# A change to a kernel

A Trainium2 kernel in raw Bass for eight cores. Each change is traced through the code before it is run; then its result is given, and at the end why.

## The inputs

From the reference program:

~~~python
kernel_name = 'mk_decoder_postln_d2_seqx_r4_b2f7f0'
~~~

The reference program's inputs, by name, type and shape, before any split over the cores:

~~~text
x: float32 [2, 1024, 256]
ctx_1024: float32 [2, 77, 256]
fside_1x16xSxS2_0: float32 [1, 16, 1024, 77]
mask_Bx1xSxS2_ik1: int32 [2, 1, 1024, 77]
L0_attn_gamma_h: float32 [256]
L0_attn_wq_h: float32 [256, 512]
L0_attn_wkv_h: float32 [256, 1024]
L0_attn_wo_h: float32 [512, 256]
L0_attn_ln_g: float32 [256]
L0_attn_ln_b: float32 [256]
L0_attn_wqkv_l: float32 [256, 1536]
L0_attn_wo_l: float32 [512, 256]
L0_attn_rt_q: float32 [256]
L0_attn_rt_kv: float32 [256]
L0_xattn_Wq: float32 [256, 256]
L0_xattn_bq: float32 [256]
L0_xattn_Wk: float32 [256, 256]
L0_xattn_bk: float32 [256]
L0_xattn_Wv: float32 [256, 256]
L0_xattn_bv: float32 [256]
L0_xattn_Wo: float32 [256, 256]
L0_ffn_fast_b: float32 [16, 16]
L0_ffn_w_fc: float32 [1024, 256]
L0_ffn_w_proj: float32 [256, 1024]
L0_ffn_u: float32 [1024, 16]
L0_ffn_v: float32 [16, 256]
L0_ffn_gate: float32 []
L1_attn_qkv_w: float32 [768, 256]
L1_attn_temperature: float32 [16, 1, 1]
L1_attn_proj_w: float32 [256, 256]
L1_attn_proj_b: float32 [256]
L1_xattn_w_out: float32 [256, 256]
L1_ffn_v_first: float32 [4, 512, 256]
L1_ffn_capital_shares: float32 [3]
L1_ffn_ln1_w: float32 [256]
L1_ffn_ln1_b: float32 [256]
L1_ffn_ln2_w: float32 [256]
L1_ffn_ln2_b: float32 [256]
L1_ffn_Wr: float32 [256, 256]
L1_ffn_Wv: float32 [256, 256]
L1_ffn_Wo: float32 [256, 256]
L1_ffn_Ws: float32 [256, 256]
L1_ffn_K_rwkv: float32 [2, 256, 1024]
L1_ffn_V_rwkv: float32 [2, 1024, 256]
L1_ffn_conf_rwkv: float32 [2, 256]
L1_ffn_W1: float32 [256, 256]
L1_ffn_W2: float32 [256, 256]
L1_ffn_W3: float32 [256, 256]
L1_ffn_conf_trans: float32 [256]
L1_ffn_w_diff: float32 [256]
L1_ffn_W_aff: float32 [256, 3]
L1_ffn_W_bridge: float32 [256, 256]
~~~

## The kernel

This version passes the check below. Parts that the changes do not touch are left out, as marked.

~~~python
from contextlib import ExitStack
import concourse.bass as bass
from concourse import mybir
F32 = mybir.dt.float32
FR = mybir.dt.float32r
BF16 = mybir.dt.bfloat16
I32 = mybir.dt.int32
ALU = mybir.AluOpType
ACT = mybir.ActivationFunctionType
AXX = mybir.AxisListType.X
P = 128
B, N, D = 2, 1024, 256
T = N // P
U = T // 2
DC = D // P
NC = 512
NH = N // NC
CORES = 8
CPB = CORES // B
NO = N // CPB
TO = NO // P
# ... lines 22 to 26 left out
KEYS = 256
H, DK = 16, 16
WIN = 64
S2 = 77
HG = 4
HID = 1024
HT = HID // P
# ... lines 34 to 44 left out
EXPERT = ("Wr", "Wv", "Wo", "Ws", "W1", "W2", "W3")
NEG = -1.0e30
EPS = 1.0e-5
FIRST_CONSTS = 4
# ... lines 49 to 54 stand in the diff
    def bank(self, k):
        return self.banks[k % len(self.banks)]
def decoder(nc, a, out):
    ctx = ExitStack()
    with ctx:
        def sb(name, cols, dt=F32, parts=P):
# ... lines 61 to 63 left out
        X = sb("X", [T, D])
        with ExitStack() as space:
            OHT = space.enter_context(nc.sbuf_tensor("OHT", [P, NSEL // P, N], FR))
        XN = sb("XN", [T, D])
        XT = sb("XT", [2, DC, NP], FR)
        XO = sb("XO", [TO, D])
        XOT = sb("XOT", [DC, NO])
# ... lines 71 to 78 left out
        ident = sb("ident", [P])
# ... lines 80 to 88 left out
        cols = sb("cols", [32])
# ... lines 90 to 94 left out
        nhalf = sb("nhalf", [32])
        warmed = sb("warmed", [3])
        st = sb("st", [T, 6])
        mv = sb("mv", [T, 2])
        ve = sb("ve", [T])
        rstd = sb("rstd", [T])
# ... lines 101 to 111 left out
        lg = sb("lg", [TO, 8])
        bids = sb("bids", [TO, 3])
        win = sb("win", [TO, 3])
        cc = sb("cc", [TO, 3])
        dd = sb("dd", [TO, 3])
        def overlay(name, off, cols):
            with ExitStack() as space:
                if off:
                    space.enter_context(nc.sbuf_tensor(f"before_{name}", [P, off], F32))
                return space.enter_context(nc.sbuf_tensor(name, [P] + list(cols), FR))
# ... lines 122 to 130 left out
        wqkvP = overlay("wqkvP", 7168, [2, DC, 3 * 512])
        W2P = overlay("W2P", 22016, [HT, D])
        W1P = overlay("W1P", 24064, [DC, HID])
        uW = overlay("uW", 18944, [HT, LRK])
        uS = overlay("uS", 19712, [HID])
# ... lines 136 to 143 stand in the diff
        xoS = overlay("xoS", 28672, [2, DC, NO])
        wkv1P = overlay("wkv1P", 24576, [2, DC, 2 * D])
        R = sb("R", [34816])
        def r(off, *dims, parts=P):
            n = 1
            for d in dims:
                n *= d
            v = R[0:parts, off:off + n]
            if len(dims) == 2:
                return v.rearrange("p (a b) -> p a b", a=dims[0])
            if len(dims) == 3:
                return v.rearrange("p (a b c) -> p a b c", a=dims[0], b=dims[1])
            if len(dims) == 4:
                return v.rearrange("p (a b c d) -> p a b c d", a=dims[0], b=dims[1], c=dims[2])
            return v
# ... lines 159 to 196 left out
        KT = r(0, HG, N)
        QT = r(4096, HG, NO)
        KQ = XN[:].rearrange("p t d -> p (t d)").rearrange("p (s h c) -> p s h c", s=4, h=H)
        V32 = r(16384, T, H, 32)
        Pb = r(20480, PB_SLOTS, 2, 2, NO)
        OTp = r(26624, HG, NO)
        OS = r(28672, NO)
        RC = r(29184, NO)
# ... lines 205 to 207 left out
        kblk1 = r(10656, DC, 8, S2)
        vpad1 = r(30208, H, 32, parts=S2)
# ... lines 210 to 222 stand in the diff
        ST = r(10240, DC, NO)
        TT = r(11264, DC, NO)
        SS2 = r(33792, DC, NO)
        hx = r(30720, 4, NC)
        sqx = r(32768, 2, NC)
        krwH = XT[:].rearrange("p i c n -> p (i c n)")[:, 0:2 * DC * HID].rearrange("p (x c n) -> p x c n", x=2, c=DC)
        PS = ctx.enter_context(nc.psum_tensor("PS", [P, 8, 512], F32))
# ... lines 230 to 232 left out
        A = ring("act_bank", [bk[i] for i in (0, 1, 2, 3)])
        V = ring("dve_bank", [bk[i] for i in (4, 5, 6, 7)])
# ... lines 235 to 241 left out
        R1 = ring("den_bank", [bk[7]])
        PJ = ring("proj_bank", [PS[:, 4:6, 0:D]])
# ... lines 244 to 253 left out
        ld_krw, ld_vrw = sem("ld_krw"), sem("ld_vrw")
        krw_high, krw_split = sem("krw_high"), sem("krw_split")
        vrw_high, vrw_split = sem("vrw_high"), sem("vrw_split")
        xos_high, xos_split = sem("xos_high"), sem("xos_split")
        st_out = sem("st_out")
# ... lines 259 to 282 left out
        ve_ready = sem("ve_ready")
        rstd_ready = sem("rstd_ready")
        xn_ready = sem("xn_ready")
# ... lines 286 to 299 left out
        sq_ready = sem("sq_ready")
# ... lines 301 to 303 left out
        ot_ready = sem("ot_ready")
# ... lines 305 to 309 left out
        lg_ready = sem("lg_ready")
        conf_ready = sem("conf_ready")
        x2_ready = sem("x2_ready")
        own_ready = sem("own_ready")
        tt_ready = sem("tt_ready")
# ... lines 315 to 318 left out
        marks = {}
# ... lines 320 to 336 left out
            def job(self, q):
                return self.n.get(q.name, 0)
            def bank(self, q):
                return q.bank(self.job(q) - 1)
            def take(self, q):
                self.n[q.name] = self.job(q) + 1
                return self.job(q)
            def claim(self, q):
                self.n[q.name] = self.job(q) + 1
                return self.job(q) > len(q.banks)
            def space(self, q):
                return self.job(q) - len(q.banks)
            def total(self, q, k=None):
                return self.job(q) if k is None else k
# ... lines 351 to 353 left out
        def _(pe):
# ... lines 355 to 358 left out
            def accumulate(dst, pairs, first=True, last=True):
                for i, (lhsT, rhs) in enumerate(pairs):
                    ins = mm(dst, lhsT, rhs, start=(first and i == 0), stop=(last and i == len(pairs) - 1))
                return ins
            def split3(wide, moving):
                return [(wide(0), moving(0)), (wide(0), moving(1)), (wide(1), moving(0))]
            def spin(n, s):
                for _ in range(n):
                    mm(s, zeros[:, 0:P], zeros[:], start=True, stop=True)
            def turn(u, src, q=V, spins=0):
# ... lines 369 to 373 left out
                pe.wait_ge(xn_ready, xn[0])
                for c in range(DC):
                    for j in range(2):
                        ins = pe.transpose(s[:, 256 * c + P * j:256 * c + P * j + P],
                                           src[:, 2 * u + j, P * c:P * c + P], ident[:])
                ins.then_inc(q.full, 1)
# ... lines 380 to 396 stand in the diff
                return XT[:, i, c, PAD + P * t:PAD + P * t + P]
            def xh(i, c, n):
                return XT[:, i, c, PAD + NC * n:PAD + NC * n + NC]
            def project(w, rhs):
                return [pair for c in range(DC) for pair in split3(lambda i: w(i, c), lambda i: rhs(i, c))]
            def mark(name, q):
                marks.setdefault(name, []).append(g.job(q))
            def routes(k):
                for n in range(NH):
                    if g.claim(V):
                        pe.wait_ge(V.free, g.space(V))
                    accumulate(g.bank(V), [(rtb[:, k, c], xT0[:, c, NC * n:NC * n + NC]) for c in range(DC)]).then_inc(V.full, 1)
# ... lines 409 to 425 left out
            for n in range(NH):
                pe.wait_ge(xt_ready, U // NH * (n + 1))
# ... lines 428 to 495 left out
            def scores(k):
# ... lines 497 to 500 left out
                for j in range(2):
# ... lines 502 to 507 left out
                    for w in range(2):
                        q = P * i + WIN * w
                        lo = WIN if (i, w) == (0, 0) else WIN * w
                        hi = KEYS - WIN if (i, w) == (T - 1, 1) else WIN * w + 3 * WIN
# ... lines 512 to 758 left out
            def split_T(i):
# ... lines 760 to 768 left out
                src = KQ[:, i % 2 if i < T else 2 + i - T].rearrange("p h c -> p (h c)")
# ... lines 770 to 804 left out
            def self_scores(i):
                hg, kt = i // (T // 2), 2 * (i % (T // 2))
# ... lines 807 to 818 left out
            def self_out(i):
                hg, kt = i // (T // 2), 2 * (i % (T // 2))
# ... lines 821 to 831 left out
            def spread(i):
                pe.wait_ge(O1.free, g.total(O1, i + 1))
                if g.claim(R1):
# ... lines 835 to 846 stand in the diff
                if i < groups:
                    self_scores(i)
# ... lines 849 to 852 left out
            assert 2 * groups % len(S1.banks) == 2
            g.claim(PJ)
            pe.wait_ge(S1.free, 2 * groups - 2)
            project_groups(0, 1)
            spread(HG - 1)
# ... lines 858 to 868 stand in the diff
                            pe.wait_ge(V.free, g.space(V))
                        s = g.bank(V)
                        mm(s[:, 0:4 * S2], xo(m, t), kblk1[:, m, 4 * hh:4 * hh + 4].rearrange("p h k -> p (h k)"),
# ... lines 872 to 908 left out
            turn_sums(0)
            cross_probs(1, 1)
# ... lines 911 to 924 stand in the diff
                if g.claim(q):
                    pe.wait_ge(q.free, g.space(q))
                s = g.bank(q)
                if spins:
                    spin(spins, s)
                    pe.wait_ge(A.free, turned_own)
                for m in range(DC):
                    ins = accumulate(s[:, NO * m:NO * m + NO], [(w7[:, w, c, P * m:P * m + P], src(c)) for c in range(DC)])
# ... lines 933 to 941 stand in the diff
                pe.wait_ge(A.free, g.space(A))
# ... lines 943 to 965 stand in the diff
            ins.then_inc(V.full, 1)
            wide(V, W1, own)
            pe.wait_ge(krw_split, 1)
            pe.wait_ge(xos_split, 1)
            for x in range(2):
                for i in range(HT // 2):
# ... lines 972 to 974 left out
                    for j in range(2):
                        m = 2 * i + j
                        ins = accumulate(s[:, NO * j:NO * j + NO], project(
# ... lines 978 to 994 stand in the diff
            s = g.bank(V)
# ... lines 996 to 1002 stand in the diff
        def _(sp):
            g = Eng(sp)
            for u in range(U):
                sp.dma_start(X[:, 2 * u:2 * u + 2], a["x"][256 * u:256 * u + 256, :].rearrange("(t p) d -> p t d", p=P)).then_inc(ld_x[u], 16)
            sp.dma_start(xT0, a["xT"].rearrange("(c p) n -> p c n", p=P)).then_inc(ld_xT, 16)
            for j in range(3):
                cut_j = slice(512 * j, 512 * j + 512)
                sp.dma_start(wqkv[:, :, cut_j], a["wqkv_l"][:, cut_j].rearrange("(c p) n -> p c n", p=P)).then_inc(ld_wqkv[j], 16)
            sp.dma_start(ctxT[:], a["ctxT"].rearrange("(c p) n -> p c n", p=P)).then_inc(ld_ctx, 16)
            sp.dma_start(ctxV[:], a["ctx"]).then_inc(ld_ctx, 16)
# ... lines 1013 to 1023 left out
            ):
                sp.dma_start(dst, src).then_inc(ld_once, 16)
            sp.dma_start(W1T, a["w_fcT"].rearrange("(c p) n -> p c n", p=P)).then_inc(ld_fc, 16)
            sp.dma_start(W2T, a["w_projT"].rearrange("(c p) n -> p c n", p=P)).then_inc(ld_proj, 16)
            sp.wait_ge(SR.full, 2 * T)
            for dst, src in ((lr_v, a["v"]), (lr_u, a["uT"]), (lr_fb, a["fbT"])):
                sp.dma_start(dst, src).then_inc(ld_low, 16)
            sp.wait_ge(V.full, g.total(V, marks["l0"][0]))
            sp.dma_start(maskI, a["maskT"]).then_inc(ld_mask, 16)
            sp.wait_ge(SO.full, NH * DC)
            sp.dma_start(wqkv1, a["qkv1T"].rearrange("(c p) n -> p c n", p=P)).then_inc(ld_wqkv1, 16)
            sp.wait_ge(projp_zero, 1)
            for h in range(H):
                sp.dma_start(projp[32 * (h % HG):32 * (h % HG) + DK, h // HG], a["projT"][DK * h:DK * h + DK, :]).then_inc(ld_w1, 16)
            sp.dma_start(projp[DK:DK + 1, 0], a["proj_b"]).then_inc(ld_w1, 16)
            sp.wait_ge(V.full, g.total(V, marks["qk"][-1]))
# ... lines 1040 to 1056 stand in the diff
            def seq(ins):
                steps[0] += 1
                ins.then_inc(const_ready, 1)
# ... lines 1060 to 1064 left out
            seq(pool.memset(nhalf[:], -0.5))
            seq(pool.memset(ident[:], 0.0))
            sel(ident[:], ALU.not_equal, 1.0, 0, [[-1, P]], 1)
# ... lines 1068 to 1079 stand in the diff
                    seq(pool.memset(upto[:], -1.0))
                if u == 1:
                    sel(upto[:], ALU.is_ge, 0.0, 0, [[-1, P]], 1)
            assert steps[0] == MASK_CONSTS, steps[0]
            for j in range(3):
                pool.wait_ge(wqkv_high, j + 1)
                cut_j = slice(512 * j, 512 * j + 512)
                pool.tensor_tensor(wqkvP[:, 1, :, cut_j], wqkv[:, :, cut_j], wqkvP[:, 0, :, cut_j].bitcast(F32), ALU.subtract).then_inc(wqkv_split, 1)
# ... lines 1088 to 1105 left out
            pool.tensor_tensor(rn0[:], ss0[:], nhalf[:, 0:T], ALU.pow).then_inc(rn0_ready, 1)
# ... lines 1107 to 1113 left out
            pool.tensor_tensor(xw0[:, 1], xw[:, 0], xw0[:, 0].bitcast(F32), ALU.subtract).then_inc(xw0_split, 1)
            for k in range(WD):
                pool.wait_ge(rs_ready, (k + 1))
                i, h = k // 2, 4 * (k % 2)
                pool.tensor_tensor(E[:, i % 2, h:h + 4], E[:, i % 2, h:h + 4],
                                         rs[:, i % 2, h:h + 4].unsqueeze(2).to_broadcast([P, 4, KEYS]), ALU.mult).then_inc(e_norm, 1)
# ... lines 1120 to 1125 left out
                if 4 <= k < 6:
                    for p in (2 * k - 8, 2 * k - 7):
                        pool.wait_ge(wo_high, p + 1)
                        pool.tensor_tensor(woP[:, 1, p], wo_l[:, p], woP[:, 0, p].bitcast(F32), ALU.subtract).then_inc(wo_split, 1)
                if k % 2 == 1 and 0 <= k // 2 - 1 < T:
                    i = k // 2 - 1
                    pool.wait_ge(OR.free, i + 1)
                    pool.tensor_tensor(oTL[:, :, P * i:P * i + P], oTs, oTH[:, :, P * i:P * i + P].bitcast(F32), ALU.subtract).then_inc(ot_low, 1)
# ... lines 1134 to 1138 left out
            pool.tensor_copy(kbP[:, 0, :, :, 0:S2], kblk0[:]).then_inc(w_step, 1)
            pool.wait_ge(w_step, 2)
            pool.tensor_tensor(kbP[:, 1, :, :, 0:S2], kblk0[:], kbP[:, 0, :, :, 0:S2].bitcast(F32), ALU.subtract).then_inc(kb_split, 1)
# ... lines 1142 to 1150 left out
            for i in range(T + 1):
# ... lines 1152 to 1155 left out
                pool.tensor_tensor(rqk[:, cols_i], rqk[:, cols_i], nhalf[:, cols_i], ALU.pow).then_inc(rqk_ready, 1)
# ... lines 1157 to 1160 left out
                pool.tensor_copy(vpad1.rearrange("p (i e) c -> p i e c", e=2)[:, :, e, DK * e:DK * e + DK],
                                 ctxV[:].rearrange("p (i e d) -> p i e d", e=2, d=DK)[:, :, e]).then_inc(kv1_ready, 1)
# ... lines 1163 to 1193 stand in the diff
                act.activation(XT[:, 0, :, PAD + 256 * u:PAD + 256 * u + 256], xy[:, u % 2], ACT.Copy).then_inc(xhi_ready, 1)
            def evac_T(u):
                k = turned[0]
                turned[0] += 1
                job = marks["turn"][U + k]
                act.wait_ge(V.full, job)
                act.activation(XT[:, 0, :, PAD + 256 * u:PAD + 256 * u + 256],
                               V.bank(job - 1).rearrange("p (c n) -> p c n", c=DC), ACT.Copy).then_inc(xth_ready, 1)
            def square(t):
                act.activation(junkq[:, t], X[:, t], ACT.Square, accum_out=ss0[:, t:t + 1]).then_inc(ss_ready, 1)
            def route_rows(k):
                if k:
                    act.wait_ge(V.free, g.total(V, marks["scol"][0]))
                for n in range(NH):
                    job = marks["srow"][k] - NH + 1 + n
                    act.wait_ge(V.full, job)
                    act.activation(Srow[:, k, NC * n:NC * n + NC], V.bank(job - 1), ACT.Copy).then_inc(V.free, 1)
            def weights_high(j):
                act.wait_ge(ld_wqkv[j], 16)
                act.activation(wqkvP[:, 0, :, 512 * j:512 * j + 512], wqkv[:, :, 512 * j:512 * j + 512], ACT.Copy).then_inc(wqkv_high, 1)
# ... lines 1214 to 1269 left out
            def window_exp(k):
# ... lines 1271 to 1276 left out
                for j in range(2):
                    for e in range(2):
                        x = h + 2 * j + e
                        ins = act.activation(E[:, i % 2, x], s[:, e, j], ACT.Exp,
                                             bias=nm[:, i % 2, x:x + 1], accum_out=sm[:, i % 2, x:x + 1])
# ... lines 1282 to 1308 left out
            for n in range(NH):
                if n == 1:
                    act.activation(warmed[:, 0:1], ones[:, 0:1], ACT.Silu)
                for m in range(DC):
# ... lines 1313 to 1317 left out
                    act.activation(qH[:, m, NC * n:NC * n + NC], V.bank(job - 1), ACT.Identity,
                                   bias=cols[:, 6 + m:7 + m]).then_inc(qh_ready, 1)
# ... lines 1320 to 1364 left out
            def split_evac(i):
                act.wait_ge(A.full, g.take(A))
                s = g.bank(A).rearrange("p (g n) -> p g n", g=HG)
                dst = KT[:, :, P * i:P * i + P] if i < T else QT[:, :, P * (i - T):P * (i - T) + P]
                act.activation(dst, s, ACT.Copy).then_inc(A.free, 1)
            act.wait_ge(A.full, g.total(A, marks["relu"][-1]))
            act.wait_ge(ld_wqkv1, 16)
            act.activation(wkv1P[:, 0], wqkv1[:, :, D:3 * D], ACT.Copy).then_inc(w_step, 1)
            zero = ones[:, 0:1].unsqueeze(2)
            pads = KQ.rearrange("p s h c -> p (s h) c")
            act.activation(pads[:, :, DK:32], zero.to_broadcast([P, 4 * H, 32 - DK]), ACT.Copy, scale=0.0).then_inc(kq_zero, 1)
            act.activation(projp, zero.to_broadcast([P, 4, D]), ACT.Copy, scale=0.0).then_inc(projp_zero, 1)
            act.wait_ge(kq_zero, 1)
            act.activation(pads[:, 0:2 * H, DK:DK + 1], zero.to_broadcast([P, 2 * H, 1]), ACT.Copy).then_inc(kq_zero, 1)
# ... lines 1379 to 1396 left out
                    act.activation(warmed[:, 1:2], ones[:, 0:1], ACT.Exp)
            for k in range(HG * T):
# ... lines 1399 to 1405 stand in the diff
                act.activation(SC[:, t, half], SC[:, t, half], ACT.Exp, scale=DK ** -0.5).then_inc(sc_exp, 1)
            def cross_evac(k):
                for i in (2 * (k % 2), 2 * (k % 2) + 1):
                    act.wait_ge(A.full, g.take(A))
                    s = g.bank(A)
                    act.activation(PTx[:, k // 2, 4 * i:4 * i + 4], s[0:S2].rearrange("p (h q) -> p h q", h=4),
                                   ACT.Copy).then_inc(A.free, 1)
            cross_exp(0)
            for k in range(2 * TO):
                if k + 1 < 2 * TO:
                    cross_exp(k + 1)
                cross_evac(k)
                if k >= 2:
# ... lines 1419 to 1438 stand in the diff
                    k = HT // 2 * x + i
                    if k >= 4:
                        act.wait_ge(sq_ready, NH * HT + k - 3)
# ... lines 1442 to 1449 stand in the diff
            g = Eng(dve)
            def done(ins):
# ... lines 1452 to 1463 stand in the diff
                    else:
                        tt(Y, s, scale[:].unsqueeze(1).to_broadcast([P, 2, D]), ALU.mult).then_inc(q.free, 1)
                        dve.wait_ge(q.free, g.total(q))
                        tt(to[:, 2 * u:2 * u + 2], Y, x, ALU.add).then_inc(dve_step, g.step())
                        dve.wait_ge(dve_step, g.steps())
                for j in range(2):
                    ins = dve.bn_stats(st[:, 2 * u + j], to[:, 2 * u + j])
                ins.then_inc(dve_step, g.step())
                dve.wait_ge(dve_step, g.steps())
                for j in range(2):
                    ins = dve.bn_aggr(mv[:, 2 * u + j], st[:, 2 * u + j])
# ... lines 1475 to 1482 stand in the diff
                dve.wait_ge(rstd_ready, (unit[0]))
# ... lines 1484 to 1496 stand in the diff
                    dve.wait_ge(xt_ready, u - 1)
                s = A.bank(marks["turn"][u] - 1).rearrange("p (c n) -> p c n", c=DC)
                for c in range(DC):
                    ins = ts(xy[:, u % 2, c], s[:, c], cols[:, c:c + 1], cols[:, 2 + c:3 + c], ALU.mult, ALU.add)
                ins.then_inc(A.free, 1)
            def low_scaled(u):
                dve.wait_ge(xhi_ready, u + 1)
                tt(XT[:, 1, :, PAD + 256 * u:PAD + 256 * u + 256], xy[:, u % 2],
                   XT[:, 0, :, PAD + 256 * u:PAD + 256 * u + 256].bitcast(F32), ALU.subtract).then_inc(xt_ready, 1)
            turned = [0]
            def split_T(u):
# ... lines 1508 to 1510 left out
                tt(XT[:, 1, :, PAD + 256 * u:PAD + 256 * u + 256], g.bank(V).rearrange("p (c n) -> p c n", c=DC),
                   XT[:, 0, :, PAD + 256 * u:PAD + 256 * u + 256].bitcast(F32), ALU.subtract).then_inc(V.free, 1)
# ... lines 1513 to 1740 left out
            for t in range(T + 1):
# ... lines 1742 to 1754 left out
                if t < T:
                    if t >= 2:
                        dve.wait_ge(A.full, g.total(A, marks["split"][t - 2]))
                    ts(KQ[:, t % 2, :, 0:DK], heads(s, 0), rqk[:, t:t + 1], None, ALU.mult).then_inc(qs_ready, 1)
                    dve.tensor_copy(V32[:, t, :, 0:DK], heads(s, 1)).then_inc(q.free, 1)
                else:
                    for j in range(TO):
                        ins = stt(KQ[:, 2 + j, :, 0:DK], heads(s, j), rqk[:, T + j:T + j + 1],
                                  tinv[:].unsqueeze(2).to_broadcast([P, H, DK]), ALU.mult, ALU.mult)
                        ins.then_inc(V.free if j == TO - 1 else qs_ready, 1)
            for hg in range(HG):
                if hg:
                    dve.wait_ge(ot_ready, hg)
# ... lines 1768 to 1778 stand in the diff
                for i in range(2 * (k % 2), 2 * (k % 2) + 2):
                    dve.wait_ge(V.full, g.take(V))
                    s = g.bank(V)[:, 0:4 * S2].rearrange("p (h k) -> p h k", h=4)
                    tt(SC[:, t, 4 * i:4 * i + 4], s, biasb[:, t, 4 * i:4 * i + 4], ALU.add).then_inc(V.free, 1)
# ... lines 1783 to 1790 left out
            def cross_out(t):
# ... lines 1792 to 1794 left out
                tt(oT1[:, :, P * t:P * t + P], s[:, 0:2 * P].rearrange("p (m q) -> p m q", m=DC), RT[:, t], ALU.mult).then_inc(V.free, 1)
# ... lines 1796 to 1799 left out
            for k in range(1, 2 * TO):
                cross_sum(k)
# ... lines 1802 to 1823 stand in the diff
                dve.wait_ge(V.full, g.take(V))
                s = g.bank(V)[:, 0:8 * TO].rearrange("p (t c) -> p t c", c=8)
                dve.tensor_copy(lg[:, :, 0:7], s[:, :, 0:7]).then_inc(V.free, 1)
                dve.wait_ge(V.free, g.total(V))
                dve.memset(lg[:, :, 7:8], 0.0).then_inc(lg_ready, 1)
                dve.wait_ge(conf_ready, 1)
                conf = lg[:, :, 0:3]
                def step(ins):
                    ins.then_inc(dve_step, g.step())
                    dve.wait_ge(dve_step, g.steps())
                step(tt(bids[:], conf, cap[:].unsqueeze(1).to_broadcast([P, TO, 3]), ALU.mult))
                step(tt(bids[:], bids[:], lg[:, :, 3:4].to_broadcast([P, TO, 3]), ALU.mult))
                step(tt(bids[:], bids[:], lg[:, :, 4:7], ALU.add))
                b0, b1, b2 = (bids[:, :, i:i + 1] for i in range(3))
                tt(win[:, :, 0:1], b0, b1, ALU.is_ge)
                tt(cc[:, :, 0:1], b0, b2, ALU.is_ge)
                tt(win[:, :, 1:2], b1, b0, ALU.is_gt)
                tt(cc[:, :, 1:2], b1, b2, ALU.is_ge)
                tt(win[:, :, 2:3], b2, b0, ALU.is_gt)
                tt(cc[:, :, 2:3], b2, b1, ALU.is_gt)
                step(ts(dd[:], conf, 1e-6, None, ALU.add))
                tt(win[:], win[:], cc[:], ALU.mult)
# ... lines 1846 to 1851 stand in the diff
                    k = HT // 2 * x + i
                    done(tt(sqx[:, k % 2], hx[:, k % 4], hx[:, k % 4], ALU.mult))
# ... lines 1854 to 1878 stand in the diff
    from concourse import mybir as _mybir
    from concourse.bass_utils import run_bass_kernel_spmd as _run
# ... lines 1881 to 1903 left out
    for core in range(CORES):
        e, quarter = core // CPB, core % CPB
        own = slice(NO * quarter, NO * quarter + NO)
# ... lines 1907 to 1920 left out
~~~

## The check

Each version is built for the chip and then run in the instruction-level simulator with its race detector on. The run must end, and the outputs must be finite and agree with the reference within bounds. A version can fail by a data race, a semaphore race, a deadlock, NaN or inf, wrong values, a read of memory that it has not written, or a refusal by the build. The simulator fills memory that was never written with NaN and refuses most reads of bytes that still belong to an earlier tile.

## Change 1, to the kernel above

~~~diff
--- before.py
+++ after.py
@@ -49,6 +49,11 @@
 MASK_CONSTS = 6
 CONSTS = 19
 ONCE = 10
+A_NORM = 4 * U + 1
+B_NORM = 4 * U + 3
+B_RESID = 4 * U + 5
+C_NORM = 4 * U + 6
+D_NORM = 4 * U + 8
 class Ring:
     def __init__(self, name, banks, full, free):
         self.name, self.banks, self.full, self.free = name, banks, full, free
@@ -136,8 +141,8 @@
         zW = overlay("zW", 20736, [2, DC, LRK])
         zS = overlay("zS", 16384, [N])
         SQ = overlay("SQ", 0, [NH, 2, HT, NC])
-        krwL = overlay("krwL", 20480, [2, DC, HID])
-        vrwH = overlay("vrwH", 11888, [2, HT, D])
+        krwL = overlay("krwL", 11888, [2, DC, HID])
+        vrwH = overlay("vrwH", 20480, [2, HT, D])
         vrwL = overlay("vrwL", 24576, [2, HT, D])
         heH = overlay("heH", 0, [2, HT, NO])
         heL = overlay("heL", 4096, [2, HT, NO])
@@ -210,13 +215,13 @@
         w_out = r(5120, DC, D)
         biasb = r(8192, TO, H, S2)
         SC = r(2256, TO, H, S2)
-        PTx = r(11888, 2, H, P, parts=S2)
+        PTx = r(20480, 2, H, P, parts=S2)
         oT1 = r(28672, DC, NO)
         RT = r(29184, TO, DC, P)
         RX = r(30720, TO, H, DK)
         XP = r(29696, TO, D)
         w7 = r(16384, 7, DC, D)
-        Krw = r(20480, 2, DC, HID)
+        Krw = r(11888, 2, DC, HID)
         Vrw = r(24576, 2, HT, D)
         SG = r(8192, DC, NO)
         G = r(9216, DC, NO)
@@ -380,17 +385,26 @@
                 mark("turn", q)
             def await_turned():
                 pe.wait_ge(V.free, g.total(V, marks["turn"][-1]))
-            def turn_own(src, ready=0, spins=0):
+            def turn_own(src):
                 if g.claim(A):
                     pe.wait_ge(A.free, g.space(A))
                 s = g.bank(A)
-                if ready:
-                    spin(spins, s)
-                    pe.wait_ge(xn_ready, ready)
                 for c in range(DC):
                     for j in range(TO):
                         ins = pe.transpose(s[:, NO * c + P * j:NO * c + P * j + P], src[:, j, P * c:P * c + P], ident[:])
                 ins.then_inc(A.full, 1)
+            def turn_tiles(src, ready, spins=0):
+                for j in range(TO):
+                    if g.claim(A):
+                        pe.wait_ge(A.free, g.space(A))
+                    s = g.bank(A)
+                    if j == 0:
+                        spin(spins, s)
+                    pe.wait_ge(xn_ready, ready + j)
+                    for c in range(DC):
+                        ins = pe.transpose(s[:, P * c:P * c + P], src[:, j, P * c:P * c + P], ident[:])
+                    ins.then_inc(A.full, 1)
+                    mark("tile", A)
             def xo(c, t):
                 return XOT[:, c, P * t:P * t + P]
             def xt(i, c, t):
@@ -835,12 +849,12 @@
                     pe.wait_ge(R1.free, g.space(R1))
                 mm(g.bank(R1)[:, 0:NO], selden[:], OS, start=True, stop=True).then_inc(R1.full, 1)
             def project_groups(lo, hi):
-                pe.wait_ge(ot_ready, hi)
                 for j in range(TO):
+                    pe.wait_ge(ot_ready, hi + (j if hi == HG else 0))
                     ins = accumulate(g.bank(PJ)[:, j], [(OTp[:, i, P * j:P * j + P], projp[:, i]) for i in range(lo, hi)],
                                      first=(lo == 0), last=(hi == HG))
-                if hi == HG:
-                    ins.then_inc(PJ.full, 1)
+                    if hi == HG:
+                        ins.then_inc(PJ.full, 1)
             for i in range(groups + 2):
                 if 1 <= i < 3:
                     spin(4, O1.banks[0])
@@ -858,11 +872,11 @@
             project_groups(1, HG - 1)
             project_groups(HG - 1, HG)
             pe.wait_ge(S1.free, g.total(S1))
-            turn_own(XO, ready=4 * U + 1, spins=14)
-            pe.wait_ge(A.free, g.total(A))
+            turn_tiles(XO, A_NORM, spins=7)
             pe.wait_ge(PJ.free, g.total(PJ))
             pe.wait_ge(kv1_ready, 2 + DC)
             def cross_scores(t):
+                pe.wait_ge(A.free, g.total(A, marks["tile"][t]))
                 for m in range(DC):
                     for hh in range(2):
                         if g.claim(V):
@@ -911,14 +925,11 @@
             cross_values(1)
             turn_sums(1)
             pe.wait_ge(ld_wout, 16)
-            if g.claim(V):
-                pe.wait_ge(V.free, g.space(V))
-            s = g.bank(V)
             for j in range(TO):
+                if g.claim(V):
+                    pe.wait_ge(V.free, g.space(V))
                 pe.wait_ge(V.free, g.total(V, marks["ov"][j]))
-                ins = accumulate(s[:, D * j:D * j + D], [(oT1[:, c, P * j:P * j + P], w_out[:, c]) for c in range(DC)])
-            ins.then_inc(V.full, 1)
-            mark("cross", V)
+                accumulate(g.bank(V)[:, 0:D], [(oT1[:, c, P * j:P * j + P], w_out[:, c]) for c in range(DC)]).then_inc(V.full, 1)
             Wr, Wv, Wo, Ws, W1, W2, W3 = range(7)
             def wide(q, w, src, spins=0):
                 turned_own = g.job(A)
@@ -933,9 +944,9 @@
                 ins.then_inc(q.full, 1)
             def own(c):
                 return XOT[:, c]
-            turn_own(XN, ready=4 * U + 2, spins=15)
+            turn_tiles(XN, B_NORM, spins=4)
             pe.wait_ge(ld_w7, 16 * 7)
-            wide(A, Wr, own, spins=4)
+            wide(A, Wr, own, spins=3)
             mark("sg", A)
             wide(V, Wv, own)
             if g.claim(A):
@@ -943,23 +954,20 @@
             state = g.bank(A)
             accumulate(state[:, 0:NO], [(w7[:, Ws, c, 0:P], own(c)) for c in range(DC)])
             pe.wait_ge(V.free, g.total(V))
+            for j in range(TO):
+                if g.claim(V):
+                    pe.wait_ge(V.free, g.space(V))
+                accumulate(g.bank(V)[:, 0:D], [(G[:, c, P * j:P * j + P], w7[:, Wo, c]) for c in range(DC)]).then_inc(V.full, 1)
+            accumulate(state[:, NO:2 * NO], [(w7[:, Ws, c, P:2 * P], own(c)) for c in range(DC)]).then_inc(A.full, 1)
+            mark("st", A)
+            turn_tiles(XN, C_NORM, spins=2)
+            turned_own = g.job(A)
+            pe.wait_ge(A.free, g.total(A, marks["st"][0]))
+            wide(A, W2, lambda c: ST[:, c])
+            mark("ss2", A)
             if g.claim(V):
                 pe.wait_ge(V.free, g.space(V))
             s = g.bank(V)
-            for j in range(TO):
-                ins = accumulate(s[:, D * j:D * j + D], [(G[:, c, P * j:P * j + P], w7[:, Wo, c]) for c in range(DC)])
-            ins.then_inc(V.full, 1)
-            accumulate(state[:, NO:2 * NO], [(w7[:, Ws, c, P:2 * P], own(c)) for c in range(DC)]).then_inc(A.full, 1)
-            mark("st", A)
-            pe.wait_ge(A.free, g.total(A, marks["st"][0]))
-            wide(A, W2, lambda c: ST[:, c])
-            mark("ss2", A)
-            turn_own(XN, ready=4 * U + 4, spins=2)
-            turned_own = g.job(A)
-            if g.claim(V):
-                pe.wait_ge(V.free, g.space(V))
-            s = g.bank(V)
-            spin(4, s)
             pe.wait_ge(A.free, turned_own)
             for t in range(TO):
                 ins = accumulate(s[:, 8 * t:8 * t + 7], [(xo(c, t), gatew[:, c, 0:7]) for c in range(DC)])
@@ -978,17 +986,6 @@
                             lambda w, c: (krwH, krwL)[w][:, x, c, P * m:P * m + P], lambda w, c: xoS[:, w, c]))
                     ins.then_inc(A.full, 1)
                     mark("expert_relu", A)
-            pe.wait_ge(vrw_split, 1)
-            for x in range(2):
-                pe.wait_ge(sq_ready, NH * HT + HT // 2 * (x + 1))
-                if g.claim(V):
-                    pe.wait_ge(V.free, g.space(V))
-                s = g.bank(V)
-                for j in range(TO):
-                    ins = accumulate(s[:, D * j:D * j + D], [pair for k in range(HT) for pair in split3(
-                        lambda w: (heH, heL)[w][:, x, k, P * j:P * j + P], lambda w: (vrwH, vrwL)[w][:, x, k])])
-                ins.then_inc(V.full, 1)
-            mark("expert", V)
             pe.wait_ge(tt_ready, 1)
             if g.claim(V):
                 pe.wait_ge(V.free, g.space(V))
@@ -996,7 +993,22 @@
             for j in range(TO):
                 ins = accumulate(s[:, D * j:D * j + D], [(TT[:, c, P * j:P * j + P], w7[:, W3, c]) for c in range(DC)])
             ins.then_inc(V.full, 1)
-            mark("end", V)
+            def expert_out(x, j, dst):
+                return accumulate(dst, [pair for k in range(HT) for pair in split3(
+                    lambda w: (heH, heL)[w][:, x, k, P * j:P * j + P], lambda w: (vrwH, vrwL)[w][:, x, k])])
+            pe.wait_ge(vrw_split, 1)
+            pe.wait_ge(sq_ready, NH * HT + HT // 2)
+            if g.claim(V):
+                pe.wait_ge(V.free, g.space(V))
+            s = g.bank(V)
+            for j in range(TO):
+                ins = expert_out(0, j, s[:, D * j:D * j + D])
+            ins.then_inc(V.full, 1)
+            pe.wait_ge(sq_ready, NH * HT + HT)
+            for j in range(TO):
+                if g.claim(V):
+                    pe.wait_ge(V.free, g.space(V))
+                expert_out(1, j, g.bank(V)[:, 0:D]).then_inc(V.full, 1)
             pe.wait_ge(V.free, g.total(V))
             pe.wait_ge(A.free, g.total(A))
         @block.sync
@@ -1040,17 +1052,18 @@
             sp.dma_start(w_out, a["w_out"].rearrange("(c p) n -> p c n", p=P)).then_inc(ld_wout, 16)
             for t in range(TO):
                 sp.dma_start(biasb[:, t], a["fside"][:, P * t:P * t + P, :].rearrange("h q k -> q h k")).then_inc(ld_bias[t], 16)
+            for x in range(2):
+                sp.dma_start(Krw[:, x], a["K_rwkv"][x].rearrange("(c p) n -> p c n", p=P)).then_inc(ld_krw, 16)
             sp.wait_ge(O1.full, HG)
             for w in EXPERT:
                 sp.dma_start(w7[:, EXPERT.index(w)], a[w].rearrange("(c p) n -> p c n", p=P)).then_inc(ld_w7, 16)
-            for x in range(2):
-                sp.dma_start(Krw[:, x], a["K_rwkv"][x].rearrange("(c p) n -> p c n", p=P)).then_inc(ld_krw, 16)
-            sp.wait_ge(PJ.full, 1)
+            sp.wait_ge(PJ.full, TO)
             for x in range(2):
                 sp.dma_start(Vrw[:, x], a["V_rwkv"][x].rearrange("(c p) n -> p c n", p=P)).then_inc(ld_vrw, 16)
-            sp.wait_ge(xn_ready, 4 * U + 5)
-            sp.dma_start(out.rearrange("(t p) d -> p t d", p=P), XO[:]).then_inc(st_out, 16)
-            sp.wait_ge(st_out, 16)
+            for t in range(TO):
+                sp.wait_ge(xn_ready, D_NORM + t)
+                sp.dma_start(out[P * t:P * t + P, :], XO[:, t]).then_inc(st_out, 16)
+            sp.wait_ge(st_out, 16 * TO)
         @block.gpsimd
         def _(pool):
             steps = [0]
@@ -1068,12 +1081,17 @@
             assert steps[0] == FIRST_CONSTS
             g = Eng(pool)
             norm = [0]
-            def rstd_unit(u=None, n=2):
-                k = norm[0]
+            def rstd_unit():
+                u = norm[0] % U
                 norm[0] += 1
-                u = k % U if u is None else u
-                pool.wait_ge(ve_ready, (k + 1))
-                pool.tensor_tensor(rstd[:, 2 * u:2 * u + n], ve[:, 2 * u:2 * u + n], nhalf[:, 0:n], ALU.pow).then_inc(rstd_ready, 1)
+                pool.wait_ge(ve_ready, norm[0])
+                pool.tensor_tensor(rstd[:, 2 * u:2 * u + 2], ve[:, 2 * u:2 * u + 2], nhalf[:, 0:2], ALU.pow).then_inc(rstd_ready, 1)
+            def rstd_tiles(n=1):
+                for t in range(TO):
+                    norm[0] += 1
+                    pool.wait_ge(ve_ready, norm[0])
+                    cut_t = slice(t, t + 1 + TO * (n - 1), TO)
+                    pool.tensor_tensor(rstd[:, cut_t], ve[:, cut_t], nhalf[:, 0:n], ALU.pow).then_inc(rstd_ready, 1)
             for u in range(U):
                 rstd_unit()
                 if u == 0:
@@ -1163,31 +1181,41 @@
             for m in range(DC):
                 pool.tensor_tensor(kblk1[:, m], ctxT[:, m].unsqueeze(1).to_broadcast([P, 8, S2]),
                                    headm[:].unsqueeze(2).to_broadcast([P, 8, S2]), ALU.mult).then_inc(kv1_ready, 1)
-            rstd_unit(0)
+            pool.wait_ge(V.full, g.total(V, marks["qk"][-1]))
+            pool.wait_ge(ld_krw, 32)
+            for x in range(2):
+                pool.tensor_copy(krwH[:, x], Krw[:, x]).then_inc(krw_high, 1)
+            rstd_tiles()
             for k in range(2 * TO):
                 t, half = k // 2, slice(8 * (k % 2), 8 * (k % 2) + 8)
                 pool.wait_ge(mx_ready, k + 1)
                 pool.tensor_tensor(SC[:, t, half], SC[:, t, half], mx[:, t, half].unsqueeze(2).to_broadcast([P, 8, S2]), ALU.subtract).then_inc(sc_shift, 1)
-            rstd_unit(0, 4)
-            rstd_unit(0)
+            rstd_tiles(2)
+            rstd_tiles()
+            pool.wait_ge(xn_ready, C_NORM + 1)
             pool.tensor_tensor(XO[:], XO[:], XP, ALU.add).then_inc(x2_ready, 1)
-            rstd_unit(0)
-            assert norm[0] == 4 * U + 4, norm[0]
+            rstd_tiles()
+            assert norm[0] == 4 * U + 4 * TO, norm[0]
         @block.scalar
         def _(act):
             g = Eng(act)
             act.dma_start(cols[:, 14:26], a["vecB"]).then_inc(ld_routes, 16)
             act.dma_start(cols[:, 0:10], a["vecA"]).then_inc(ld_routes, 16)
-            def evac_own(scale=None, bias=None):
+            def evac_own():
                 act.wait_ge(A.full, g.take(A))
-                s = g.bank(A).rearrange("p (c n) -> p c n", c=DC)
-                for c in range(DC):
+                act.activation(XOT[:], g.bank(A).rearrange("p (c n) -> p c n", c=DC), ACT.Copy).then_inc(A.free, 1)
+            def evac_tiles(scale=None, bias=None):
+                for t in range(TO):
+                    act.wait_ge(A.full, g.take(A))
+                    s = g.bank(A)[:, 0:D].rearrange("p (c n) -> p c n", c=DC)
+                    cut_t = slice(P * t, P * t + P)
                     if scale is None:
-                        ins = act.activation(XOT[:, c], s[:, c], ACT.Copy)
+                        ins = act.activation(XOT[:, :, cut_t], s, ACT.Copy)
                     else:
-                        ins = act.activation(XOT[:, c], s[:, c], ACT.Identity, scale=cols[:, scale + c:scale + c + 1],
-                                             bias=cols[:, bias + c:bias + c + 1])
-                ins.then_inc(A.free, 1)
+                        for c in range(DC):
+                            ins = act.activation(XOT[:, c, cut_t], s[:, c], ACT.Identity, scale=cols[:, scale + c:scale + c + 1],
+                                                 bias=cols[:, bias + c:bias + c + 1])
+                    ins.then_inc(A.free, 1)
             turned = [0]
             def high_scaled(u):
                 act.wait_ge(A.free, g.take(A))
@@ -1399,7 +1427,7 @@
                 act.wait_ge(S1.full, g.take(S1))
                 s = g.bank(S1)
                 act.activation(Pb[:, k % PB_SLOTS].rearrange("p e k n -> p (e k n)"), s.rearrange("p b n -> p (b n)"), ACT.Exp).then_inc(S1.free, 1)
-            evac_own()
+            evac_tiles()
             def cross_exp(k):
                 t, half = k // 2, slice(8 * (k % 2), 8 * (k % 2) + 8)
                 act.wait_ge(sc_shift, k + 1)
@@ -1419,20 +1447,21 @@
                     act.wait_ge(A.full, g.take(A))
                     act.activation(RT[:, k - 2], g.bank(A)[:, 0:2 * P].rearrange("p (m q) -> p m q", m=DC), ACT.Copy).then_inc(A.free, 1)
             act.activation(warmed[:, 2:3], ones[:, 0:1], ACT.Sigmoid)
-            act.wait_ge(ld_krw, 32)
-            for x in range(2):
-                act.activation(krwH[:, x], Krw[:, x], ACT.Copy).then_inc(krw_high, 1)
-            evac_own(18, 20)
-            for dst, fn in ((SG, ACT.Sigmoid), (ST, ACT.Copy), (SS2, ACT.Sigmoid)):
+            act.wait_ge(ld_vrw, 32)
+            act.wait_ge(V.full, g.total(V, marks["ov"][-1]))
+            act.activation(vrwH[:, 0], Vrw[:, 0], ACT.Copy).then_inc(vrw_high, 1)
+            evac_tiles(18, 20)
+            act.activation(vrwH[:, 1], Vrw[:, 1], ACT.Copy).then_inc(vrw_high, 1)
+            for dst, fn in ((SG, ACT.Sigmoid), (ST, ACT.Copy)):
                 act.wait_ge(A.full, g.take(A))
                 act.activation(dst, g.bank(A).rearrange("p (m n) -> p m n", m=DC), fn).then_inc(A.free, 1)
-                if dst is SG:
-                    act.wait_ge(ld_vrw, 32)
-                    for x in range(2):
-                        act.activation(vrwH[:, x], Vrw[:, x], ACT.Copy).then_inc(vrw_high, 1)
-            evac_own(22, 24)
+            evac_tiles(22, 24)
             act.wait_ge(A.free, g.total(A))
             act.activation(xoS[:, 0], XOT[:], ACT.Copy).then_inc(xos_high, 1)
+            act.wait_ge(A.full, g.take(A))
+            act.activation(SS2, g.bank(A).rearrange("p (m n) -> p m n", m=DC), ACT.Sigmoid).then_inc(A.free, 1)
+            act.wait_ge(lg_ready, 1)
+            act.activation(lg[:, :, 0:4], lg[:, :, 0:4], ACT.Sigmoid).then_inc(conf_ready, 1)
             for x in range(2):
                 for i in range(HT // 2):
                     act.wait_ge(A.full, g.take(A))
@@ -1442,8 +1471,6 @@
                     act.activation(hx[:, k % 4], g.bank(A), ACT.Relu).then_inc(A.free, 1)
                     act.wait_ge(A.free, g.total(A))
                     act.activation(heH[:, x, 2 * i:2 * i + 2].rearrange("p m n -> p (m n)"), hx[:, k % 4], ACT.Square).then_inc(sqh_ready, 1)
-            act.wait_ge(lg_ready, 1)
-            act.activation(lg[:, :, 0:4], lg[:, :, 0:4], ACT.Sigmoid).then_inc(conf_ready, 1)
         @block.vector
         def _(dve):
             tt, ts, stt = dve.tensor_tensor, dve.tensor_scalar, dve.scalar_tensor_tensor
@@ -1452,12 +1479,12 @@
                 ins.then_inc(dve_step, g.step())
                 dve.wait_ge(dve_step, g.steps())
             unit = [0]
-            def stats(u, q=None, of=X, to=None, scale=None, again=False):
+            def stats(u, q=None, of=X, to=None, scale=None):
                 x = of[:, 2 * u:2 * u + 2]
                 to = of if to is None else to
                 if q is not None:
                     dve.wait_ge(q.full, g.take(q))
-                    s = g.bank(q) if q is PJ else g.bank(q).rearrange("p (t d) -> p t d", t=2)
+                    s = g.bank(q).rearrange("p (t d) -> p t d", t=2)
                     if scale is None:
                         tt(to[:, 2 * u:2 * u + 2], s, x, ALU.add).then_inc(q.free, 1)
                         dve.wait_ge(q.free, g.total(q))
@@ -1475,8 +1502,6 @@
                 ins.then_inc(dve_step, g.step())
                 dve.wait_ge(dve_step, g.steps())
                 ins = ts(ve[:, 2 * u:2 * u + 2], mv[:, 2 * u:2 * u + 2, 1], EPS, None, ALU.add)
-                if again:
-                    ins = ts(ve[:, 2:4], mv[:, 0:2, 1], 1.0 + EPS, EPS * EPS, ALU.mult, ALU.add)
                 ins.then_inc(ve_ready, 1)
             def normalise(u, dst, src=X):
                 unit[0] += 1
@@ -1484,13 +1509,22 @@
                 for t in (2 * u, 2 * u + 1):
                     ins = ts(dst[:, t], src[:, t], mv[:, t, 0:1], rstd[:, t:t + 1], ALU.subtract, ALU.mult)
                 ins.then_inc(xn_ready, 1)
-            def normalise_both():
-                unit[0] += 1
-                dve.wait_ge(rstd_ready, unit[0])
-                for dst, k in ((XN, 2), (XO, 0)):
-                    for t in range(TO):
-                        ins = ts(dst[:, t], XO[:, t], mv[:, t, 0:1], rstd[:, k + t:k + t + 1], ALU.subtract, ALU.mult)
-                    ins.then_inc(xn_ready, 1)
+            def tile_stats(t, x, again=False):
+                done(dve.bn_stats(st[:, t], x[:, t]))
+                done(dve.bn_aggr(mv[:, t], st[:, t]))
+                if again:
+                    ts(ve[:, TO + t:TO + t + 1], mv[:, t, 1:2], 1.0 + EPS, EPS * EPS, ALU.mult, ALU.add)
+                ts(ve[:, t:t + 1], mv[:, t, 1:2], EPS, None, ALU.add).then_inc(ve_ready, 1)
+            def tile_sum(t, to, again=False):
+                dve.wait_ge(V.full, g.take(V))
+                tt(to[:, t], g.bank(V)[:, 0:D], XO[:, t], ALU.add).then_inc(V.free, 1)
+                dve.wait_ge(V.free, g.total(V))
+                tile_stats(t, to, again)
+            def tile_norm(dst, src=XO, k=0):
+                for t in range(TO):
+                    unit[0] += 1
+                    dve.wait_ge(rstd_ready, unit[0])
+                    ts(dst[:, t], src[:, t], mv[:, t, 0:1], rstd[:, k + t:k + t + 1], ALU.subtract, ALU.mult).then_inc(xn_ready, 1)
             def scale_turned(u):
                 dve.wait_ge(A.full, g.total(A, marks["turn"][u]))
                 if u >= 2:
@@ -1768,11 +1802,26 @@
                 dve.wait_ge(O1.full, g.take(O1))
                 dve.tensor_copy(OS, g.bank(O1)[:, 0:NO]).then_inc(O1.free, 1)
                 dve.wait_ge(R1.full, g.take(R1))
-                dve.reciprocal(RC, g.bank(R1)[:, 0:NO]).then_inc(R1.free, 1)
-                dve.wait_ge(R1.free, g.total(R1))
-                tt(OTp[:, hg], OS, RC, ALU.mult).then_inc(ot_ready, 1)
-            stats(0, PJ, XO)
-            normalise(0, XO, XO)
+                if hg < HG - 1:
+                    dve.reciprocal(RC, g.bank(R1)[:, 0:NO]).then_inc(R1.free, 1)
+                    dve.wait_ge(R1.free, g.total(R1))
+                    tt(OTp[:, hg], OS, RC, ALU.mult).then_inc(ot_ready, 1)
+                if hg == 1:
+                    for x in range(2):
+                        dve.wait_ge(krw_high, x + 1)
+                        ins = tt(krwL[:, x], Krw[:, x], krwH[:, x].bitcast(F32), ALU.subtract)
+                    ins.then_inc(krw_split, 1)
+            for t in range(TO):
+                cut_t = slice(P * t, P * t + P)
+                done(dve.reciprocal(RC[:, cut_t], g.bank(R1)[:, cut_t]))
+                tt(OTp[:, HG - 1, cut_t], OS[:, cut_t], RC[:, cut_t], ALU.mult).then_inc(ot_ready, 1)
+            g.take(PJ)
+            for t in range(TO):
+                dve.wait_ge(PJ.full, t + 1)
+                done(tt(XO[:, t], g.bank(PJ)[:, t], XO[:, t], ALU.add))
+                tile_stats(t, XO)
+            dve.memset(dd[:, 0:1, 0:1], 0.0).then_inc(PJ.free, 1)
+            tile_norm(XO)
             def cross_max(k):
                 t, half = k // 2, slice(8 * (k % 2), 8 * (k % 2) + 8)
                 dve.wait_ge(ld_bias[t], 16)
@@ -1802,22 +1851,23 @@
                 if k == 2:
                     cross_out(0)
             cross_out(1)
-            stats(0, V, XO, again=True)
-            normalise_both()
-            for x in range(2):
-                dve.wait_ge(krw_high, x + 1)
-                ins = tt(krwL[:, x], Krw[:, x], krwH[:, x].bitcast(F32), ALU.subtract)
-            ins.then_inc(krw_split, 1)
-            dve.wait_ge(xn_ready, 4 * U + 3)
-            dve.wait_ge(A.free, g.total(A, marks["sg"][0]))
-            dve.wait_ge(V.full, g.take(V))
-            tt(G, g.bank(V).rearrange("p (m n) -> p m n", m=DC), SG, ALU.mult).then_inc(V.free, 1)
-            stats(0, V, XO, XP)
-            normalise(0, XN, XP)
+            for t in range(TO):
+                tile_sum(t, XO, again=True)
+            tile_norm(XN, k=TO)
+            for t in range(TO):
+                ins = ts(XO[:, t], XO[:, t], mv[:, t, 0:1], rstd[:, t:t + 1], ALU.subtract, ALU.mult)
+            ins.then_inc(xn_ready, 1)
             for x in range(2):
                 dve.wait_ge(vrw_high, x + 1)
                 ins = tt(vrwL[:, x], Vrw[:, x], vrwH[:, x].bitcast(F32), ALU.subtract)
             ins.then_inc(vrw_split, 1)
+            dve.wait_ge(xn_ready, B_RESID)
+            dve.wait_ge(A.free, g.total(A, marks["sg"][0]))
+            dve.wait_ge(V.full, g.take(V))
+            tt(G, g.bank(V).rearrange("p (m n) -> p m n", m=DC), SG, ALU.mult).then_inc(V.free, 1)
+            for t in range(TO):
+                tile_sum(t, XP)
+            tile_norm(XN, XP)
             dve.wait_ge(xos_high, 1)
             tt(xoS[:, 1], XOT[:], xoS[:, 0].bitcast(F32), ALU.subtract).then_inc(xos_split, 1)
             def shares():
@@ -1846,6 +1896,12 @@
                 step(dve.reciprocal(dd[:], dd[:]))
                 step(tt(dd[:], dd[:], conf, ALU.mult))
                 step(tt(cc[:], dd[:], win[:], ALU.mult))
+            shares()
+            dve.wait_ge(V.full, g.take(V))
+            dve.wait_ge(A.free, g.total(A, marks["ss2"][0]))
+            tt(TT, g.bank(V).rearrange("p (m n) -> p m n", m=DC), SS2, ALU.mult).then_inc(V.free, 1)
+            dve.wait_ge(V.free, g.total(V))
+            dve.memset(dd[:, 0:1, 0:1], 0.0).then_inc(tt_ready, 1)
             for x in range(2):
                 for i in range(HT // 2):
                     dve.wait_ge(A.free, g.total(A, marks["expert_relu"][HT // 2 * x + i]))
@@ -1854,25 +1910,21 @@
                     dve.wait_ge(sqh_ready, NH * HT + k + 1)
                     tt(heL[:, x, 2 * i:2 * i + 2].rearrange("p m n -> p (m n)"), sqx[:, k % 2],
                        heH[:, x, 2 * i:2 * i + 2].rearrange("p m n -> p (m n)").bitcast(F32), ALU.subtract).then_inc(sq_ready, 1)
-            shares()
-            dve.wait_ge(V.full, g.take(V))
-            dve.wait_ge(A.free, g.total(A, marks["ss2"][0]))
-            tt(TT, g.bank(V).rearrange("p (m n) -> p m n", m=DC), SS2, ALU.mult).then_inc(V.free, 1)
-            dve.wait_ge(V.free, g.total(V))
-            dve.memset(dd[:, 0:1, 0:1], 0.0).then_inc(tt_ready, 1)
-            for x in range(3):
+            dve.wait_ge(x2_ready, 1)
+            for x in (2, 0):
                 dve.wait_ge(V.full, g.take(V))
+                dve.wait_ge(V.free, g.job(V) - 1)
                 s = g.bank(V).rearrange("p (t d) -> p t d", t=2)
-                if x == 0:
-                    dve.wait_ge(x2_ready, 1)
-                else:
-                    dve.wait_ge(V.free, g.total(V, g.job(V) - 1))
                 for t in range(TO):
                     ins = stt(XO[:, t], s[:, t], cc[:, t, x:x + 1], XO[:, t], ALU.mult, ALU.add)
                 ins.then_inc(V.free, 1)
             dve.wait_ge(V.free, g.total(V))
-            stats(0, None, XO)
-            normalise(0, XO, XO)
+            for t in range(TO):
+                dve.wait_ge(V.full, g.take(V))
+                stt(XO[:, t], g.bank(V)[:, 0:D], cc[:, t, 1:2], XO[:, t], ALU.mult, ALU.add).then_inc(V.free, 1)
+                dve.wait_ge(V.free, g.total(V))
+                tile_stats(t, XO)
+            tile_norm(XO)
 def kernel(**inputs):
     import numpy as _np
     import concourse.bacc as _bacc
~~~

### Trace

1. The hunks in diff order.
 - Constants: `A_NORM`=17, `B_NORM`=19, `B_RESID`=21, `C_NORM`=22, `D_NORM`=24 (U=4).
 - Layout in R: Krw/krwL move from 20480 to 11888; vrwH and PTx move from 11888 to 20480.
 - PE `turn_own` loses its options; `turn_tiles` takes one A job per 128-row tile.
 - `project_groups`: per-tile `ot_ready` wait and per-tile PJ.full.
 - `cross_scores` waits per tile; the cross output, Wo and expert 1 become two V jobs each.
 - W2 moves behind the third turn, and W3 moves ahead of the experts.
 - sp: Krw loads earlier, Vrw waits for PJ.full 2, and the store is split per tile.
 - Pool: `rstd_tiles`, the krwH copies, and a `C_NORM + 1` wait.
 - ACT: `evac_tiles`, new vrwH positions, SS2 and the confidence sigmoid before the relus.
 - DVE: `tile_stats`, `tile_sum`, `tile_norm`, a split last softmax division, krwL at hg==1, and a new final order.

2. Normalisation counts. Sixteen unit increments precede. `tile_norm(XO)` gives 17, 18; `tile_norm(XN, k=TO)` gives 19, 20; the residual loop gives 21; `tile_norm(XN, XP)` gives 22, 23; the last gives 24, 25. PE waits `ready + j`: 17/18, 19/20, 22/23. sp waits 24 and 25, and `st_out` ends at 32 from two DMAs. Pool's norm count is 16 + 4·2 = 24, as its assert demands. All counts agree.

3. rstd indices. `slice(t, t + 1 + TO * (n - 1), TO)` with n=2 gives columns {0,2} then {1,3}; with n=1, column t. DVE writes ve[2+t] first and ve[t] with the increment, so one ve_ready covers both on that in-order engine. Before ve is rewritten in the next round, DVE has waited for the prior rstd_ready of both tiles. mv is read in the residual loop and rewritten only after `dve.wait_ge(xn_ready, B_RESID)`. Nothing is left open here.

4. Last self-attention group. Does dropping R1.free at hg=3 starve anyone? R1 has one bank; the fourth `spread` claims job 4 and needs free 3, given by hg 0..2. R1 is bank 7, shared with V. PE's next V claim comes after `pe.wait_ge(PJ.free, g.total(PJ))`. DVE signals that by the memset, which follows both `done(dve.reciprocal(...))` reads of bank 7. The reuse is ordered.

5. Is OS complete when the split multiply reads it? R1.full comes from `spread(3)`, which waits `O1.free` total 4, the increment of the OS copy. RC's previous reader is covered by `dve.wait_ge(ot_ready, hg)` with 3. Then ot_ready goes 4, 5, and the last `project_groups` waits 4 for j=0 and 5 for j=1. PE reads OTp columns 0..127 while DVE writes 128..255. Bytes disjoint.

6. PJ is `PS[:, 4:6, 0:D]`: tile 0 in bank 4, tile 1 in bank 5. DVE reads bank 4 at PJ.full 1 while PE may write bank 5. The Trainium skill puts a collision on one bank and quadrant, so different banks are clean. sp's Vrw load into 24576..28672 covers OTp at 26624..27648 and old Pb; it waits PJ.full 2, when every projection matmul has completed.

7. Krw at 11888 spans 4096 columns, to 15984. Printed layer-two neighbours: KT 0..4096, QT to 5120, w_out to 5632, biasb 8192..10656, kblk1 10656..11888, V32 from 16384. None overlaps. The older SQ (0..16384) and wqkvP (to 13312) belong to earlier work; sp issues Krw after `V.full` of `marks["qk"][-1]`. Which views lines 159 to 196 and 205 to 207 place there is left out; no printed line conflicts. In the expert phase TT ends at 11776 and w7 starts at 16384.

8. krwH lies over XT. Pool waits the same last qk V.full. Per the Trainium skill's TensorE page, matmuls complete in program order, so the layer-two projections that read XT have ended. `ld_krw` 32 counts both loads. krwL overwrites Krw element for element, and DVE waits `krw_high, x + 1`, so Pool's reads of that half are finished. DVE sits at hg==1 until then; sp's load needs no later DVE step, and Pool's printed work before it is tied to qk. No cycle appears.

9. PTx at 20480..24576 replaces Pb space. ACT writes it after A.full of cross transposes issued after the self outputs, so Pb's reads are over. vrwH[0] is copied into the same bytes after `V.full` at `marks["ov"][-1]`. PE waits `V.free` at `marks["ov"][j]` before using oT1, which identifies that mark as the cross-value product. PTx is consumed by then. w7 ends at 19968, so it does not touch vrwH.

10. A-job order. PE: two tiles, cross jobs, two tiles, Wr, state, two tiles, W2, eight relus. ACT: `evac_tiles()`, cross work, `evac_tiles(18, 20)`, SG, ST, `evac_tiles(22, 24)`, SS2, relus. They match. `marks["tile"][0]` and `[1]` are the first turn's, appended before `cross_scores` is traced. Tile 0 scores read XOT columns 0..127 while ACT may write 128..255. Wr has `spins=3`, so it waits for both tile evacuations; the gate waits `turned_own`, taken before W2's claim. XOT's rewrite in turn three follows the PE's `own` reads because A.full of that turn is later in PE order.

11. V-job order. PE: cross 2, Wv 1, Wo 2, gate 1, W1 1, W3 1, expert 0 1, expert 1 2. DVE: `tile_sum` twice, G, `tile_sum` twice, `shares`, TT, x=2, x=0, then two tiles with cc column 1. Coefficients fit: 2 for W3, 0 and 1 for the experts. Numbering the gate g, the last job is g+5 and needs only g+1 free; DVE frees g and g+1 before the square loop. Successive jobs rotate over four banks, so evacuation and the next write do not meet.

12. Can the moved confidence sigmoid lock ACT? It waits `lg_ready`. DVE reaches `shares` after xos_split, for which ACT has already written xoS[0]. PE issues W2, then the gate, which needs only evacuated tiles and V space. SS2 is freed ahead of the lg wait. ACT then proceeds to the relus, and TT needs W1 and SS2, both available. The square loop needs no W3 evacuation. `sq_ready` reaches +4 and +8 for the two expert waits. The chain runs forward.

13. XO and XP. Pool adds XP into XO after xn_ready 23, past every DVE read of XO in round three; DVE waits x2_ready before the weighted sums. x=0 waits `g.job(V) - 1`, the x=2 increment, and each final tile waits V.free before its statistics. XN is rewritten in round three only after Wv's V.full, later in PE order than the second turn's transposes. The store of tile 0 and the write of tile 1 are disjoint.

14. Legality. Pool's new operands are SBUF only, and f32 to float32r `tensor_copy` already appears for kbP. `mv[:, t, 1:2]` and `ve[:, t:t + 1]` are both [P,1]. Transposes fill 256 columns of one bank. ACT's Copy into `XOT[:, :, cut_t]` matches its [P,2,128] source.

15. Weighing. No printed line yields a fault. The riskiest new access is the early Krw load and krwH copy; the waits on `marks["qk"][-1]` and `ld_krw` 32 close it on the printed lines. The remaining doubt is the unseen R views and the left-out scratch use during qk. The forecast is that the version passes.

Verdict before the run: it passes the check (chance of passing: 82 in 100).

### Result

The version passed the check. It also gave the right result on a Trainium2 chip.

## Why change 1 passed

A near version deadlocked:

~~~text
DeadlockException: Deadlock detected!
simulate(): machine quiescent with 5 timeline(s) still parked — deadlock:
  Core 0: PE is stuck at I-2725 (EventSemaphore, just after kernel.py:366): dve_bank_free (Sem103) is 80 and must be >= 81. Everything found on this core that adds to it has run; DVE I-4841 (TensorScalarPtr, kernel.py:1928) is the last in program order.
  Core 0: ACT is stuck at I-4858 (EventSemaphore, just after kernel.py:1477): barrier_Pool_Activation_PE_DVE_SP_release (Sem97) is 0 and must be >= 1. PL I-4867 (EventSemaphore) would add 4, but comes 1 instruction after I-4866, where PL is stuck.
[cut]
~~~

From that version to this one:

~~~diff
--- before.py
+++ after.py
@@ -947,5 +947,5 @@
             turn_tiles(XN, B_NORM, spins=4)
             pe.wait_ge(ld_w7, 16 * 7)
-            wide(A, Wr, own, spins=4)
+            wide(A, Wr, own, spins=3)
             mark("sg", A)
             wide(V, Wv, own)
@@ -966,8 +966,4 @@
             wide(A, W2, lambda c: ST[:, c])
             mark("ss2", A)
-            if g.claim(V):
-                pe.wait_ge(V.free, g.space(V))
-            s = g.bank(V)
-            spin(4, s)
             if g.claim(V):
                 pe.wait_ge(V.free, g.space(V))
~~~

The easiest place to break is the V ring's bookkeeping. The change splits and reorders V jobs, and PE and DVE each keep their own count. From the gate on, PE claims gate, W1, W3, expert 0 and two expert 1 tiles: six jobs. DVE frees six: `shares`, TT, the two trips of `for x in (2, 0)`, and two in the last tile loop. So PE's closing `pe.wait_ge(V.free, g.total(V))` can be met.

The near version differs in one spin count and in one extra block after `mark("ss2", A)`: a claim of V, `s = g.bank(V)` and `spin(4, s)`, followed at once by a second claim. That spin job increments nothing in `V.full` and has no `take` on DVE, so PE's total runs one ahead. The message shows it: PE needs `dve_bank_free` at 81, it is 80, and everything that adds to it has run. Its ACT line is consequence, waiting at the closing barrier.

The rule comes from the code: each claim of V needs one increment of `V.free`. In the kernel before the change the same `spin(4, s)` was harmless, because the gate used that very claim and bank. The change drops the spin and keeps the one claim for the gate.

The trace in hindsight. Step 11 decided it: it lists the V jobs on both engines, and its tally of g to g+5 recounts correctly. The near version is exactly that tally off by one. Steps 7 to 9 rest partly on left-out lines: the older views of R, the readers of XT, and the meaning of `marks["ov"]`. The pass settles the step 7 and 8 doubt about the early `Krw` load and the `krwH` copy for the check, and the chip run also gave the right result. Step 15 ranked that load as riskiest; the near run points to the ring count instead.

To carry over. When a change splits, merges or moves jobs on a ring counted separately by producer and consumer, list every claim against every free, including claims used only for warm-up matmuls.
